# A change to a kernel

A Trainium2 kernel in Tile for eight cores. Each change is traced through the code before it is run; then its result is given, and at the end why.

## The inputs

From the reference program:

~~~python
kernel_name = 'mk_cond_resid_d2_seqx_r8_35dda5'
~~~

The reference program's inputs, by name, type and shape, before any split over the cores:

~~~text
x: bfloat16 [128, 32, 128]
cond_1024: bfloat16 [128, 128]
L0_cond_gate_w: bfloat16 [384, 4]
L0_cond_gate_b: bfloat16 [4]
L0_cond_time_w: bfloat16 [128, 8]
L0_cond_time_b: bfloat16 [8]
L0_cond_ew1: bfloat16 [4, 128, 512]
L0_cond_eb1: bfloat16 [4, 512]
L0_cond_ew2: bfloat16 [4, 512, 128]
L0_cond_eb2: bfloat16 [4, 128]
L0_cond_sw1: bfloat16 [128, 512]
L0_cond_sb1: bfloat16 [512]
L0_cond_sw2: bfloat16 [512, 128]
L0_cond_sb2: bfloat16 [128]
L1_cond_router_W: bfloat16 [256, 8]
L1_cond_router_bias: bfloat16 [8]
L1_cond_w1: bfloat16 [128, 256]
L1_cond_w3: bfloat16 [128, 256]
L1_cond_w2: bfloat16 [256, 128]
L1_cond_W1e: bfloat16 [8, 128, 128]
L1_cond_W2e: bfloat16 [8, 128, 128]
~~~

## The kernel

This version passes the check below.

~~~python
import numpy as np
import ml_dtypes
import concourse.bass as bass
from concourse import mybir
from concourse.replica_groups import get_cc_xor_peer_info
BF = mybir.dt.bfloat16
F32 = mybir.dt.float32
AF = mybir.ActivationFunctionType
OP = mybir.AluOpType
AX = mybir.AxisListType
EI = mybir.EngineType
def input_shard_spec():
    ax = ("core_a", "core_b", "hbm")
    return {"x": (ax, None, None), "cond_1024": (ax, None)}
def _consts():
    P = np.arange(128)
    q, b = P // 16, P % 16
    ident6 = 6.0 * np.eye(128)
    sel = np.zeros((128, 4, 3, 16))
    for j in range(4):
        l = q * 4 + j
        head, wrist = l < 10, (l >= 10) & (l < 20)
        sel[P, j, 0, b] = 1.0
        sel[P, j, 1, b] = ~wrist
        sel[P, j, 2, b] = ~head
    tie = np.tile(np.arange(8) * 2.0**-22, (128, 1))
    return np.concatenate([ident6, sel.reshape(128, 192), tie], axis=1).astype(ml_dtypes.bfloat16)
RNG = {
    0: [(0, 512)], 3: [(0, 512)], 4: [(0, 512)],
    1: [(0, 96), (160, 320), (416, 512)],
    2: [(96, 256), (320, 512)],
}
CUT = {
    0: [(0, 256), (256, 512)],
    1: [(0, 96), (160, 256), (256, 320), (416, 512)],
    2: [(96, 256), (320, 512)],
}
ORDER = [0, 3, 1, 2, 4]
def kernel(tc, ins, outs):
    nc = tc.nc
    out = outs[0]
    g = {k.replace("L0_cond_", "a_").replace("L1_cond_", "b_"): v for k, v in ins.items()}
    cdram = nc.inline_tensor(_consts(), name="kconsts")
    with (
        tc.sbuf_pool(name="w", bufs=1) as wp,
        tc.sbuf_pool(name="s", bufs=1) as sp,
        tc.sbuf_pool(name="hb", bufs=2) as hp,
        tc.sbuf_pool(name="he", bufs=4) as hep,
        tc.psum_pool(name="ph", bufs=3) as ph,
        tc.psum_pool(name="py", bufs=3) as py,
        tc.psum_pool(name="pa", bufs=1) as pa,
        tc.psum_pool(name="pm", bufs=1) as pm,
        tc.manual_schedule(engines={EI.PE, EI.Activation, EI.SP, EI.DVE}),
    ):
        x_tok = sp.tile([128, 4, 128], BF, name="x_tok")
        nc.sync.dma_start(out=x_tok[:].rearrange("p j d -> p (j d)"), in_=g["x"].rearrange("b (q j) d -> q b (j d)", j=4))
        ew1 = [wp.tile([128, 512], BF, name=f"ew1_{e}") for e in range(5)]
        ew2 = [wp.tile([128, 4, 128], BF, name=f"ew2_{e}") for e in range(5)]
        def ld1(eng, e):
            eng.dma_start(out=ew1[e][:], in_=g["a_ew1"][e, :, :] if e < 4 else g["a_sw1"][:, :])
        def ld2(eng, e):
            s = g["a_ew2"][e, :, :] if e < 4 else g["a_sw2"][:, :]
            eng.dma_start(out=ew2[e][:].rearrange("p c d -> p (c d)"), in_=s.rearrange("(p c) d -> p (c d)", c=4))
        cst = wp.tile([128, 328], BF, name="cst")
        ident6 = cst[:, 0:128]
        tie = cst[:, 320:328]
        sel = cst[:, 128:320].rearrange("p (j s) -> p j s", j=4)
        b1h = sp.tile([128, 5, 4], BF, name="b1h")
        b2h = sp.tile([128, 5], BF, name="b2h")
        tc_tok = sp.tile([16, 128], BF, name="tc_tok")
        gw = sp.tile([128, 3, 4], BF, name="gw")
        tw = sp.tile([128, 8], BF, name="tw")
        rw = sp.tile([128, 2, 8], BF, name="rw")
        brow = sp.tile([1, 12], BF, name="brow")
        rb = sp.tile([128, 8], BF, name="rb")
        w1 = wp.tile([128, 256], BF, name="w1")
        w3 = wp.tile([128, 256], BF, name="w3")
        w2 = wp.tile([128, 2, 128], BF, name="w2")
        we1 = wp.tile([128, 8, 128], BF, name="we1")
        we2 = wp.tile([128, 8, 128], BF, name="we2")
        ident = sp.tile([128, 128], BF, name="ident")
        nc.gpsimd.memset(ident[:], 1.0)
        nc.gpsimd.affine_select(out=ident[:], in_=ident[:], compare_op=OP.is_equal, fill=0.0, base=0,
                                pattern=[[-1, 128]], channel_multiplier=1)
        with nc.allow_non_contiguous_dma(reason="small vectors"):
            ld1(nc.scalar, 0)
            nc.sync.dma_start(out=b1h[:, 0:4, :], in_=g["a_eb1"].rearrange("e (p c) -> p e c", c=4))
            ld2(nc.sync, 0)
            nc.sync.dma_start(out=cst[:], in_=cdram[:, :])
            nc.sync.dma_start(out=gw[:], in_=g["a_gate_w"].rearrange("(k d) e -> d k e", k=3))
            ld1(nc.sync, 3)
            nc.sync.dma_start(out=tc_tok[:], in_=g["cond_1024"][:, :])
            ld2(nc.sync, 3)
            for e in (1, 2, 4):
                ld1(nc.sync, e)
                ld2(nc.sync, e)
            nc.sync.dma_start(out=b1h[:, 4, :], in_=g["a_sb1"].rearrange("(p c) -> p c", c=4))
            nc.gpsimd.dma_start(out=tw[:], in_=g["a_time_w"][:, :])
            nc.gpsimd.dma_start(out=brow[:, 0:4], in_=g["a_gate_b"][None, :])
            nc.gpsimd.dma_start(out=brow[:, 4:12], in_=g["a_time_b"][None, :])
            nc.gpsimd.dma_start(out=b2h[:, 0:4], in_=g["a_eb2"].rearrange("e d -> d e"))
            nc.gpsimd.dma_start(out=b2h[:, 4:5], in_=g["a_sb2"][:, None])
            nc.gpsimd.dma_start(out=rw[:], in_=g["b_router_W"].rearrange("(k d) e -> d k e", k=2))
            nc.gpsimd.dma_start(out=rb[:], in_=g["b_router_bias"][None, :].broadcast_to([128, 8]))
            nc.sync.dma_start(out=w1[:], in_=g["b_w1"][:, :])
            nc.sync.dma_start(out=w3[:], in_=g["b_w3"][:, :])
            nc.sync.dma_start(out=we1[:], in_=g["b_W1e"].rearrange("e c h -> c e h"))
            nc.sync.dma_start(out=w2[:].rearrange("p c d -> p (c d)"), in_=g["b_w2"].rearrange("(p c) d -> p (c d)", c=2))
            nc.sync.dma_start(out=we2[:], in_=g["b_W2e"].rearrange("e h c -> h e c"))
        zt = sp.tile([128, 512], BF, name="zt")
        nc.vector.memset(zt[:], 0.0)
        warm = sp.tile([128, 1], F32, name="warm")
        nc.vector.memset(warm[:], 0.0)
        warm2 = sp.tile([128, 1], F32, name="warm2")
        nc.scalar.activation(out=warm2[:], in_=warm[:], func=AF.Gelu_apprx_tanh)
        ebase = sp.tile([16, 4], F32, name="ebase")
        nc.vector.memset(ebase[:], float(np.float32(np.e)))
        zz = sp.tile([16, 8], F32, name="zz")
        nc.vector.memset(zz[:, 4:8], -3e38)
        ones32 = sp.tile([16, 128], F32, name="ones32")
        nc.vector.memset(ones32[:], 1.0)
        pw = ph.tile([128, 512], F32, name="pw", tag="h")
        for n in (512, 512, 512, 512, 192):
            nc.tensor.matmul(pw[:, 0:n], lhsT=zt[:, 0:128], rhs=zt[:, 0:n], start=True, stop=True)
        pt = [ph.tile([128, 2, 8, 16], BF, name="pt", tag="h") for _ in range(2)]
        for j in range(4):
            nc.tensor.transpose(pt[j // 2][:, j % 2, :, :].rearrange("d q b -> d (q b)"), x_tok[:, j, :], ident[:])
        xT = sp.tile([128, 2, 8, 2, 16], BF, name="xT")
        nc.vector.tensor_copy(out=xT[:, 0].rearrange("d q j b -> d j q b"), in_=pt[0][:])
        nc.scalar.copy(out=xT[:, 1].rearrange("d q j b -> d j q b"), in_=pt[1][:])
        xTf = xT[:].rearrange("d h q j b -> d (h q j b)")
        pw2 = ph.tile([128, 512], F32, name="pw2", tag="h")
        nc.tensor.matmul(pw2[:, 0:384], lhsT=zt[:, 0:128], rhs=zt[:, 0:384], start=True, stop=True)
        b1 = sp.tile([128, 5, 4], F32, name="b1")
        nc.vector.tensor_copy(out=b1[:, 0:4, :], in_=b1h[:, 0:4, :])
        b2 = sp.tile([128, 5], F32, name="b2")
        gw32 = sp.tile([128, 3, 4], F32, name="gw32")
        tw32 = sp.tile([128, 8], F32, name="tw32")
        brow32 = sp.tile([1, 12], F32, name="brow32")
        U = [(e, c) for e in ORDER[:4] for c in range(4)] + [(4, u) for u in range(4)]
        NU = len(U)
        pst, hst, yst = {}, {}, {}
        def w1_mm(k):
            e, c = U[k]
            p = ph.tile([128, 512], F32, name="p_h", tag="h")
            pst[k] = p
            if e == 4:
                h, cp = c // 2, c % 2
                for s in range(2):
                    nc.tensor.matmul(p[:, 256 * s:256 * s + 256], lhsT=ew1[4][:, 2 * cp + s::4], rhs=xTf[:, 256 * h:256 * h + 256], start=(s == 0), stop=True, skip_group_check=True)
                return
            o = 0
            for a_, b_ in ([(0, 256), (256, 512)] if k == 0 else RNG[e]):
                nc.tensor.matmul(p[:, o:o + b_ - a_], lhsT=ew1[e][:, c::4], rhs=xTf[:, a_:b_], start=(o == 0), stop=True, skip_group_check=True)
                o += b_ - a_
        def width(e):
            return sum(b_ - a_ for a_, b_ in RNG[e])
        def gelu0(k, s=None):
            e, c = U[k]
            p = pst[k]
            if e not in hst:
                hst[e] = hp.tile([128, 4, 512], BF, name="h", tag="h")
            if e == 4:
                h, cp = c // 2, c % 2
                for s_ in range(2) if s is None else [s]:
                    nc.scalar.activation(out=hst[4][:, 2 * cp + s_, 256 * h:256 * h + 256], in_=p[:, 256 * s_:256 * s_ + 256], func=AF.Gelu_apprx_tanh, bias=b1[:, 4, 2 * cp + s_:2 * cp + s_ + 1])
                return
            n = width(e)
            nc.scalar.activation(out=hst[e][:, c, 0:n], in_=p[:, 0:n], func=AF.Gelu_apprx_tanh, bias=b1[:, e, c:c + 1])
        def w2_mm(k):
            e, c = U[k]
            if e == 4:
                h, cp = c // 2, c % 2
                for s in range(2):
                    cc_ = 2 * cp + s
                    mm(acc_at(256 * h, 256 * h + 256), ew2[4][:, cc_, :], hst[4][:, cc_, 256 * h:256 * h + 256], start=(cc_ == 0), stop=(cc_ == 3))
                return
            if c == 0:
                yst[e] = py.tile([128, 512], F32, name="p_y", tag="y")
            n = width(e)
            nc.tensor.matmul(yst[e][:, 0:n], lhsT=ew2[e][:, c, :], rhs=hst[e][:, c, 0:n], start=(c == 0), stop=(c == 3), skip_group_check=True)
        acc = {}
        def acc_at(a_, b_):
            h = a_ // 256
            if h not in acc:
                acc[h] = (py if h else pa).tile([128, 256], F32, name="acc", tag="y" if h else "a")
            return acc[h][:, a_ - 256 * h:b_ - 256 * h]
        misc = pm.tile([128, 512], F32, name="misc", tag="m")
        pagg, ptc, plg, pgb = misc[:, 0:48], misc[:, 48:64], misc[0:16, 64:76], misc[:, 128:192]
        prt = misc[:, 192:224].rearrange("p (j e) -> p j e", j=4)
        def mm(out, lhsT, rhs, start=False, stop=True):
            nc.tensor.matmul(out, lhsT=lhsT, rhs=rhs, start=start, stop=stop, skip_group_check=True)
        w1_mm(0)
        w1_mm(1)
        for j in range(4):
            mm(pagg, x_tok[:, j, :], sel[:, j, :], start=(j == 0))
        gelu0(0)
        w1_mm(2)
        mm(ptc, tc_tok[:], ident[0:16, 0:16])
        w2_mm(0)
        agg = sp.tile([128, 48], F32, name="agg")
        nc.vector.tensor_scalar(out=agg[:, 0:16], in0=pagg[:, 0:16], scalar1=1.0 / 32, scalar2=None, op0=OP.mult)
        nc.vector.tensor_scalar(out=agg[:, 16:48], in0=pagg[:, 16:48], scalar1=1.0 / 22, scalar2=None, op0=OP.mult)
        nc.vector.tensor_scalar(out=tw32[:], in0=tw[:], scalar1=0.5, scalar2=None, op0=OP.mult)
        nc.vector.tensor_copy(out=gw32[:], in_=gw[:])
        gelu0(1)
        w1_mm(3)
        w2_mm(1)
        th = sp.tile([128, 16], F32, name="th")
        nc.scalar.activation(out=th[:], in_=ptc, func=AF.Tanh, scale=0.5)
        gelu0(2)
        si = sp.tile([128, 16], F32, name="si")
        nc.vector.scalar_tensor_tensor(out=si[:], in0=th[:], scalar=1.0, in1=ptc, op0=OP.add, op1=OP.mult)
        nc.vector.tensor_copy(out=brow32[:, 0:8], in_=brow[:, 0:8])
        nc.vector.tensor_tensor(out=brow32[:, 8:12], in0=brow[:, 8:12], in1=tie[0:1, 0:4], op=OP.subtract)
        w1_mm(4)
        mm(plg[:, 0:12], ones32[0:1, 0:16], brow32[:, 0:12])
        mm(plg[:, 4:12], si[:], tw32[:])
        for k in range(3):
            mm(plg[:, 0:4], agg[:, 16 * k:16 * k + 16], gw32[:, k, :])
        tcr = sp.tile([128, 16, 8], BF, name="tcr")
        nc.vector.tensor_copy(out=tcr[:], in_=ptc.unsqueeze(2).broadcast_to([128, 16, 8]))
        w2_mm(2)
        gelu0(3)
        w1_mm(5)
        w2_mm(3)
        lg = sp.tile([16, 4], F32, name="lg")
        nc.vector.tensor_copy(out=lg[:], in_=plg[:, 0:4])
        z = zz[:, 0:4]
        nc.vector.scalar_tensor_tensor(out=z, in0=plg[:, 4:8], scalar=1.0, in1=lg[:], op0=OP.add, op1=OP.mult)
        nc.vector.tensor_tensor(out=z, in0=z, in1=plg[:, 8:12], op=OP.add)
        m8 = sp.tile([16, 8], F32, name="m8")
        nc.vector.max(out=m8[:], in_=zz[:])
        zs = sp.tile([16, 4], F32, name="zs")
        nc.vector.tensor_scalar(out=zs[:], in0=z, scalar1=m8[:, 0:1], scalar2=None, op0=OP.subtract)
        E4 = sp.tile([16, 4], F32, name="E4")
        nc.gpsimd.tensor_tensor(out=E4[:], in0=ebase[:], in1=zs[:], op=OP.pow)
        nc.vector.tensor_copy(out=b2[:], in_=b2h[:])
        nc.vector.tensor_copy(out=b1[:, 4, :], in_=b1h[:, 4, :])
        xJ = sp.tile([128, 4, 16, 8], BF, name="xJ")
        for h in range(2):
            nc.gpsimd.tensor_copy(out=xJ[:, 2 * h:2 * h + 2].rearrange("d j b q -> d j q b"), in_=xT[:, h].rearrange("d q j b -> d j q b"))
        we = sp.tile([16, 4], F32, name="we")
        ss = sp.tile([16, 2], F32, name="ss")
        nc.vector.scalar_tensor_tensor(out=we[:], in0=z, scalar=m8[:, 1:2], in1=E4[:], op0=OP.is_ge, op1=OP.mult, accum_out=ss[:, 0:1])
        nc.vector.tensor_reduce(out=ss[:, 1:2], in_=E4[:], axis=AX.X, op=OP.add)
        dn = sp.tile([16, 1], F32, name="dn")
        nc.vector.scalar_tensor_tensor(out=dn[:], in0=ss[:, 1:2], scalar=1e-8, in1=ss[:, 0:1], op0=OP.mult, op1=OP.add)
        nc.vector.reciprocal(out=dn[:], in_=dn[:])
        W4 = sp.tile([16, 4, 16], F32, name="W4")
        nc.vector.scalar_tensor_tensor(out=W4[:], in0=we[:].unsqueeze(2).broadcast_to([16, 4, 16]), scalar=dn[:],
                                       in1=ident[0:16, 0:16].unsqueeze(1).broadcast_to([16, 4, 16]), op0=OP.mult, op1=OP.mult)
        gbc = sp.tile([128, 4, 16], F32, name="gbc")
        rbp = sp.tile([128, 8], F32, name="rbp")
        tg = {}
        def gate(e):
            n = width(e)
            tg[e] = hep.tile([128, 512], BF, name="tg", tag="tg")
            nc.vector.scalar_tensor_tensor(
                out=tg[e][:, 0:n].rearrange("p (l b) -> p l b", b=16), in0=yst[e][:, 0:n].rearrange("p (l b) -> p l b", b=16),
                scalar=b2[:, e:e + 1], in1=gbc[:, e, :].unsqueeze(1).broadcast_to([128, n // 16, 16]), op0=OP.add, op1=OP.mult)
        def add_gated(e, h):
            o = 0
            for a_, b_ in CUT[e]:
                if a_ // 256 == h:
                    mm(acc_at(a_, b_), ident[:], tg[e][:, o:o + b_ - a_], stop=False)
                o += b_ - a_
        lo = sp.tile([128, 2, 2, 16, 8], BF, name="lo")
        x1 = sp.tile([128, 2, 2, 16, 8], BF, name="x1")
        x1f = x1[:].rearrange("d h j b q -> d (h j b q)")
        lof = lo[:].rearrange("d h j b q -> d (h j b q)")
        def half(t, h):
            return t[h][:].rearrange("d (q j b) -> d q j b", q=8, j=2)
        def make_x1(h):
            nc.vector.tensor_scalar(out=lo[:, h].rearrange("d j b q -> d q j b"), in0=half(acc, h), scalar1=b2[:, 4:5], scalar2=None, op0=OP.add)
            nc.vector.tensor_tensor(out=x1f[:, 256 * h:256 * h + 256], in0=lof[:, 256 * h:256 * h + 256],
                                    in1=xJ[:].rearrange("d j b q -> d (j b q)")[:, 256 * h:256 * h + 256], op=OP.add)
        p13, u1s, v = {}, {}, {}
        def sh_w(h, which, pool, tag):
            p = pool.tile([128, 2, 256], F32, name="p_sh", tag=tag)
            w = (w1, w3)[which]
            for c in range(2):
                mm(p[:, c, :], w[:, c::2], x1f[:, 256 * h:256 * h + 256], start=(c == 0))
            p13.setdefault(h, []).append(p)
        def sh_tanh(h):
            u1s[h] = hp.tile([128, 2, 256], F32, name="u1", tag="u1")
            nc.scalar.activation(out=u1s[h][:], in_=p13[h][0][:], func=AF.Tanh, scale=0.5)
        def sh_p3(h):
            p13[h].append(hp.tile([128, 2, 256], BF, name="p3s", tag="p3s"))
            nc.scalar.copy(out=p13[h][2][:], in_=p13[h][1][:])
        def sh_a(h):
            v[h] = hp.tile([128, 2, 256], BF, name="v1", tag="v1")
            nc.vector.scalar_tensor_tensor(out=v[h][:], in0=u1s[h][:], scalar=1.0, in1=p13[h][0][:], op0=OP.add, op1=OP.mult)
        def sh_v(h):
            eng = nc.gpsimd if len(p13[h]) == 3 else nc.vector
            eng.tensor_tensor(out=v[h][:], in0=v[h][:], in1=p13[h][-1][:], op=OP.mult)
        def sh_mul(h):
            sh_a(h)
            sh_v(h)
        def rt_mm(h):
            for j in (2 * h, 2 * h + 1):
                mm(prt[:, j, :], lof[:, 128 * j:128 * j + 128], rw[:, 0, :])
        R = [128, 4, 8]
        u4, u2, S, wt, qt, s2, ms, mc, mx = [sp.tile(R, F32, name=n) for n in ("u4", "u2", "S", "wt", "qt", "s2", "ms", "mc", "mx")]
        den, rr, cb = [sp.tile([128, 4], F32, name=n) for n in ("den", "rr", "cb")]
        comb = sp.tile(R, BF, name="comb")
        def per_tok(t):
            return t[:].unsqueeze(2).broadcast_to(R)
        def rt_tanh():
            nc.scalar.activation(out=u4[:], in_=prt, func=AF.Tanh, scale=0.25)
            nc.scalar.activation(out=u2[:], in_=prt, func=AF.Tanh, scale=0.5)
        def rt_a():
            nc.gpsimd.tensor_tensor(out=qt[:], in0=u4[:], in1=u4[:], op=OP.mult)
            nc.gpsimd.tensor_scalar(out=qt[:], in0=qt[:], scalar1=1.0, scalar2=None, op0=OP.add)
            nc.vector.tensor_scalar(out=wt[:], in0=u4[:], scalar1=1.0, scalar2=None, op0=OP.add)
            nc.vector.scalar_tensor_tensor(out=S[:], in0=u2[:], scalar=0.5, in1=rbp[:].unsqueeze(1).broadcast_to(R), op0=OP.mult, op1=OP.add)
            nc.vector.tensor_tensor(out=wt[:], in0=wt[:], in1=wt[:], op=OP.mult)
            for j in range(4):
                nc.vector.max(out=mx[:, j, :], in_=S[:, j, :])
            nc.vector.reciprocal(out=qt[:], in_=qt[:])
            nc.vector.tensor_tensor(out=mc[:], in0=S[:], in1=mx[:, :, 1:2].broadcast_to(R), op=OP.is_ge)
            nc.vector.tensor_tensor(out=s2[:], in0=wt[:], in1=qt[:], op=OP.mult)
            nc.vector.tensor_tensor(out=ms[:], in0=mc[:], in1=s2[:], op=OP.mult)
        def rt_b():
            nc.vector.tensor_reduce(out=den[:], in_=ms[:], axis=AX.X, op=OP.add)
            nc.vector.tensor_scalar(out=rr[:], in0=den[:], scalar1=0.5, scalar2=1e-9, op0=OP.mult, op1=OP.add)
            nc.vector.tensor_scalar(out=cb[:], in0=den[:], scalar1=2e-9, scalar2=None, op0=OP.is_le)
            nc.vector.reciprocal(out=rr[:], in_=rr[:])
            nc.vector.tensor_tensor(out=mc[:], in0=mc[:], in1=per_tok(cb), op=OP.mult)
            nc.vector.tensor_tensor(out=ms[:], in0=ms[:], in1=per_tok(rr), op=OP.mult)
            nc.vector.tensor_tensor(out=comb[:], in0=ms[:], in1=mc[:], op=OP.max)
        gelu0(4)
        w1_mm(6)
        w2_mm(4)
        for k in range(5, 16):
            gelu0(k)
            w1_mm(k + 2)
            if k == 10:
                mm(pgb, ones32[:], W4[:].rearrange("p e b -> p (e b)"))
                nc.vector.tensor_copy(out=gbc[:].rearrange("p e b -> p (e b)"), in_=pgb)
                gate(0)
            w2_mm(k)
            if k == 10:
                nc.vector.scalar_tensor_tensor(out=rbp[:], in0=rb[:], scalar=0.5, in1=tie, op0=OP.add, op1=OP.subtract)
                gate(3)
            if k == 11:
                mm(prt, tcr[:].rearrange("p b q -> p (b q)"), rw[:, 1, :].unsqueeze(1).broadcast_to([128, 4, 8]))
                for j in range(4):
                    mm(prt[:, j, :], xJ[:, j].rearrange("d b q -> d (b q)"), rw[:, 0, :])
            if k == 12:
                gate(1)
                nc.gpsimd.tensor_tensor(out=tg[0][:], in0=tg[0][:], in1=tg[3][:], op=OP.add)
            if k == 15:
                gate(2)
        gelu0(16)
        w1_mm(18)
        w2_mm(16)
        gelu0(17)
        for h in range(2):
            if h:
                w1_mm(19)
                gelu0(18)
                w2_mm(18)
            for e in (1, 2, 0):
                add_gated(e, h)
            if h:
                rt_mm(0)
                sh_w(0, 0, py, "y")
                sh_w(0, 1, py, "y")
                gelu0(19)
                w2_mm(19)
            else:
                w2_mm(17)
            make_x1(h)
        warm4 = sp.tile([128, 1], F32, name="warm4")
        nc.scalar.activation(out=warm4[:], in_=hst[4][:, 3, 511:512], func=AF.Gelu)
        hes, bcs = {}, {}
        oacc = [pa.tile([128, 2, 128], F32, name="oaccA", tag="a"), None]
        def e_w(h, i):
            p = ph.tile([128, 2, 256], F32, name="p_e", tag="h")
            for s in range(2):
                mm(p[:, s, :], we1[:, 2 * i + s, :], x1f[:, 256 * h:256 * h + 256], start=(s == 0))
            hes[h, i] = p
        def e_g(h, i):
            p = hes[h, i]
            he = sp.tile([128, 2, 256], BF, name=f"he{h}{i}")
            nc.scalar.activation(out=he[:], in_=p[:], func=AF.Gelu)
            hes[h, i] = he
        def accum(h, t, rhs, first=False, last=False):
            for j in range(2):
                mm(oacc[h][:, j, :], t[:, 128 * j:128 * j + 128], rhs, start=(first and j == 0), stop=(last and j == 1))
        def bc_mm(h, i, pool=py, tag="y"):
            bc = pool.tile([128, 2, 256], BF, name="bc", tag=tag)
            for s in range(2):
                for j in range(2):
                    nc.tensor.transpose(bc[:, s, 128 * j:128 * j + 128], comb[:, 2 * h + j, 2 * i + s:2 * i + s + 1].broadcast_to([128, 128]), ident[:])
            bcs[h, i] = bc
        def gmul(h, i):
            hg = hep.tile([128, 2, 256], BF, name="hg", tag="hg")
            nc.vector.tensor_tensor(out=hg[:], in0=hes.pop((h, i))[:], in1=bcs[h, i][:], op=OP.mult)
            bcs[h, i] = hg
        def e_acc(h, i):
            hg = bcs.pop((h, i))
            for s in range(2):
                accum(h, hg[:, s, :], we2[:, 2 * i + s, :], last=(i == 3 and s == 1))
        def res_acc(h):
            accum(h, x1f[:, 256 * h:256 * h + 256], ident6, first=True)
        def sh_acc(h):
            for c in range(2):
                accum(h, v[h][:, c, :], w2[:, c, :])
        osb = sp.tile([128, 2, 256], BF, name="osb")
        def evac(h):
            nc.scalar.mul(out=osb[:, h, :], in_=oacc[h][:].rearrange("p j d -> p (j d)"), mul=1.0 / 6)
        def keep_warm(h, n):
            for _ in range(n):
                mm(oacc[h][:].rearrange("p j d -> p (j d)"), zt[:, 0:128], zt[:, 0:256])
        e_w(0, 0)
        e_w(0, 1)
        rt_mm(1)
        rt_tanh()
        e_g(0, 0)
        rt_a()
        rt_b()
        e_w(0, 2)
        res_acc(0)
        sh_tanh(0)
        e_g(0, 1)
        sh_p3(0)
        sh_mul(0)
        sh_w(1, 0, pm, "m")
        keep_warm(0, 3)
        sh_w(1, 1, ph, "h")
        e_g(0, 2)
        sh_tanh(1)
        e_w(0, 3)
        e_g(0, 3)
        e_w(1, 0)
        sh_p3(1)
        e_g(1, 0)
        bc_mm(0, 0)
        gmul(0, 0)
        bc_mm(0, 1)
        gmul(0, 1)
        sh_mul(1)
        e_w(1, 1)
        e_g(1, 1)
        e_acc(0, 0)
        bc_mm(0, 2)
        gmul(0, 2)
        e_acc(0, 1)
        e_w(1, 2)
        e_g(1, 2)
        bc_mm(0, 3)
        gmul(0, 3)
        sh_acc(0)
        e_acc(0, 2)
        e_w(1, 3)
        e_g(1, 3)
        bc_mm(1, 0)
        gmul(1, 0)
        oacc[1] = pm.tile([128, 2, 128], F32, name="oaccB", tag="m")
        res_acc(1)
        bc_mm(1, 1)
        gmul(1, 1)
        e_acc(0, 3)
        evac(0)
        e_acc(1, 0)
        bc_mm(1, 2)
        gmul(1, 2)
        sh_acc(1)
        e_acc(1, 1)
        bc_mm(1, 3)
        gmul(1, 3)
        e_acc(1, 2)
        e_acc(1, 3)
        evac(1)
        every = sp.tile([128, 2, 7, 256], BF, name="every")
        odst = out.rearrange("(r b) (q j) d -> r b q (j d)", r=8, j=4)
        def dst(a_, b_, fs):
            return odst[a_:b_, :, :, fs].rearrange("r b q f -> (b q) r f")
        tot = [sum(bin(get_cc_xor_peer_info(r, r).peer_dma_mask).count("1") for r in rs) for rs in ((1, 2, 3), (4, 5, 6, 7))]
        with tc.collective(replica_groups=[list(range(8))], shared_outs=[every[:]], sems=4) as cc:
            for arm in tc.SwitchCoreId(engines=[EI.Pool, EI.SP], n=128):
                rank = arm.logical % 8
                if rank:
                    peer = get_cc_xor_peer_info(arm.logical, rank, node_id_4=arm.node_id_4)
                    for h in range(2):
                        cc.remote_dma(every[:, h, rank - 1, :], osb[:, h, :], remote_sem=cc.sems[2 * h + (rank > 3)], pid=peer.peer_pid,
                                      routing_id=peer.peer_routing_id, dma_engine_mask=peer.peer_dma_mask)
                else:
                    cc.wait_entry_barrier(synchronizes=[every[:]])
                    for h in range(2):
                        fs = slice(256 * h, 256 * h + 256)
                        nc.sync.dma_start(out=dst(0, 1, fs), in_=osb[:, h:h + 1, :])
                        for n, (a_, b_) in enumerate(((1, 4), (4, 8))):
                            cc.wait_inc(cc.sems[2 * h + n], tot[n], acquire=[every[:, h, a_ - 1:b_ - 1, :]])
                            nc.sync.dma_start(out=dst(a_, b_, fs), in_=every[:, h, a_ - 1:b_ - 1, :])
~~~

## The check

Each version is built for the chip and then run in the instruction-level simulator with its race detector on. The run must end, and the outputs must be finite and agree with the reference within bounds. A version can fail by a data race, a semaphore race, a deadlock, NaN or inf, wrong values, a read of memory that it has not written, or a refusal by the build. The simulator fills memory that was never written with NaN and refuses most reads of bytes that still belong to an earlier tile. Tile gives a tile its slot at its first write; tiles of one tag take their slots in the order in which the code first writes them, while other ready work may be reordered; a deadlock over slots is found when the kernel is built. The race detector takes semaphore waits and drains, with what follows from them, as order. Queue order serves between TensorE's matmuls and transposes, except in the row-tile case below; on another engine it does not order a compute instruction's write after an earlier compute instruction's read, whatever the distance. It also counts as data races, when nothing orders them, two engines on one PSUM bank and 32-partition quadrant, reads included; two matmuls from different row tiles of one tiling mode into one bank and quadrant; and two Pool instructions in which different Q7 cores both read or both write the same 16 partitions, the cores being counted from each operand's start partition. A wait on an engine's compute instruction covers its earlier compute instructions. Most reads of SBUF or PSUM bytes last written under another tensor's name are refused, padding included.

## Change 1, to the kernel above

~~~diff
--- before.py
+++ after.py
@@ -117,6 +117,9 @@
         nc.vector.memset(ebase[:], float(np.float32(np.e)))
         zz = sp.tile([16, 8], F32, name="zz")
         nc.vector.memset(zz[:, 4:8], -3e38)
+        pm1 = sp.tile([1, 32], BF, name="pm1")
+        nc.vector.memset(pm1[:, 0:16], 1.0)
+        nc.vector.memset(pm1[:, 16:32], -1.0)
         ones32 = sp.tile([16, 128], F32, name="ones32")
         nc.vector.memset(ones32[:], 1.0)
         pw = ph.tile([128, 512], F32, name="pw", tag="h")
@@ -131,12 +134,13 @@
         xTf = xT[:].rearrange("d h q j b -> d (h q j b)")
         pw2 = ph.tile([128, 512], F32, name="pw2", tag="h")
         nc.tensor.matmul(pw2[:, 0:384], lhsT=zt[:, 0:128], rhs=zt[:, 0:384], start=True, stop=True)
+        xJ = sp.tile([128, 4, 16, 8], BF, name="xJ")
+        nc.gpsimd.tensor_copy(out=xJ[:, 0:2].rearrange("d j b q -> d j q b"), in_=xT[:, 0].rearrange("d q j b -> d j q b"))
         b1 = sp.tile([128, 5, 4], F32, name="b1")
         nc.vector.tensor_copy(out=b1[:, 0:4, :], in_=b1h[:, 0:4, :])
         b2 = sp.tile([128, 5], F32, name="b2")
         gw32 = sp.tile([128, 3, 4], F32, name="gw32")
         tw32 = sp.tile([128, 8], F32, name="tw32")
-        brow32 = sp.tile([1, 12], F32, name="brow32")
         U = [(e, c) for e in ORDER[:4] for c in range(4)] + [(4, u) for u in range(4)]
         NU = len(U)
         pst, hst, yst = {}, {}, {}
@@ -173,20 +177,22 @@
                 h, cp = c // 2, c % 2
                 for s in range(2):
                     cc_ = 2 * cp + s
-                    mm(acc_at(256 * h, 256 * h + 256), ew2[4][:, cc_, :], hst[4][:, cc_, 256 * h:256 * h + 256], start=(cc_ == 0), stop=(cc_ == 3))
+                    mm(acc_at(256 * h, 256 * h + 256), ew2[4][:, cc_, :], hst[4][:, cc_, 256 * h:256 * h + 256], start=(h not in opened), stop=(cc_ == 3))
+                    opened.add(h)
                 return
             if c == 0:
                 yst[e] = py.tile([128, 512], F32, name="p_y", tag="y")
             n = width(e)
             nc.tensor.matmul(yst[e][:, 0:n], lhsT=ew2[e][:, c, :], rhs=hst[e][:, c, 0:n], start=(c == 0), stop=(c == 3), skip_group_check=True)
-        acc = {}
+        acc, opened = {}, set()
         def acc_at(a_, b_):
             h = a_ // 256
             if h not in acc:
                 acc[h] = (py if h else pa).tile([128, 256], F32, name="acc", tag="y" if h else "a")
             return acc[h][:, a_ - 256 * h:b_ - 256 * h]
         misc = pm.tile([128, 512], F32, name="misc", tag="m")
-        pagg, ptc, plg, pgb = misc[:, 0:48], misc[:, 48:64], misc[0:16, 64:76], misc[:, 128:192]
+        pagg, plg, pgb = misc[:, 0:48], misc[0:16, 64:76], misc[:, 128:192]
+        ptc = py.tile([128, 16], F32, name="ptc", tag="y")[:]
         prt = misc[:, 192:224].rearrange("p (j e) -> p j e", j=4)
         def mm(out, lhsT, rhs, start=False, stop=True):
             nc.tensor.matmul(out, lhsT=lhsT, rhs=rhs, start=start, stop=stop, skip_group_check=True)
@@ -196,7 +202,7 @@
             mm(pagg, x_tok[:, j, :], sel[:, j, :], start=(j == 0))
         gelu0(0)
         w1_mm(2)
-        mm(ptc, tc_tok[:], ident[0:16, 0:16])
+        mm(ptc, tc_tok[:], ident[0:16, 0:16], start=True)
         w2_mm(0)
         agg = sp.tile([128, 48], F32, name="agg")
         nc.vector.tensor_scalar(out=agg[:, 0:16], in0=pagg[:, 0:16], scalar1=1.0 / 32, scalar2=None, op0=OP.mult)
@@ -211,15 +217,12 @@
         gelu0(2)
         si = sp.tile([128, 16], F32, name="si")
         nc.vector.scalar_tensor_tensor(out=si[:], in0=th[:], scalar=1.0, in1=ptc, op0=OP.add, op1=OP.mult)
-        nc.vector.tensor_copy(out=brow32[:, 0:8], in_=brow[:, 0:8])
-        nc.vector.tensor_tensor(out=brow32[:, 8:12], in0=brow[:, 8:12], in1=tie[0:1, 0:4], op=OP.subtract)
         w1_mm(4)
-        mm(plg[:, 0:12], ones32[0:1, 0:16], brow32[:, 0:12])
+        mm(plg[:, 0:12], pm1[:, 0:16], brow[:, 0:12])
+        mm(plg[:, 8:12], pm1[:, 16:32], tie[0:1, 0:4])
         mm(plg[:, 4:12], si[:], tw32[:])
         for k in range(3):
             mm(plg[:, 0:4], agg[:, 16 * k:16 * k + 16], gw32[:, k, :])
-        tcr = sp.tile([128, 16, 8], BF, name="tcr")
-        nc.vector.tensor_copy(out=tcr[:], in_=ptc.unsqueeze(2).broadcast_to([128, 16, 8]))
         w2_mm(2)
         gelu0(3)
         w1_mm(5)
@@ -235,11 +238,11 @@
         nc.vector.tensor_scalar(out=zs[:], in0=z, scalar1=m8[:, 0:1], scalar2=None, op0=OP.subtract)
         E4 = sp.tile([16, 4], F32, name="E4")
         nc.gpsimd.tensor_tensor(out=E4[:], in0=ebase[:], in1=zs[:], op=OP.pow)
+        tcr = sp.tile([128, 16, 8], BF, name="tcr")
+        nc.vector.tensor_copy(out=tcr[:], in_=ptc.unsqueeze(2).broadcast_to([128, 16, 8]))
         nc.vector.tensor_copy(out=b2[:], in_=b2h[:])
         nc.vector.tensor_copy(out=b1[:, 4, :], in_=b1h[:, 4, :])
-        xJ = sp.tile([128, 4, 16, 8], BF, name="xJ")
-        for h in range(2):
-            nc.gpsimd.tensor_copy(out=xJ[:, 2 * h:2 * h + 2].rearrange("d j b q -> d j q b"), in_=xT[:, h].rearrange("d q j b -> d j q b"))
+        nc.gpsimd.tensor_copy(out=xJ[:, 2:4].rearrange("d j b q -> d j q b"), in_=xT[:, 1].rearrange("d q j b -> d j q b"))
         we = sp.tile([16, 4], F32, name="we")
         ss = sp.tile([16, 2], F32, name="ss")
         nc.vector.scalar_tensor_tensor(out=we[:], in0=z, scalar=m8[:, 1:2], in1=E4[:], op0=OP.is_ge, op1=OP.mult, accum_out=ss[:, 0:1])
@@ -263,7 +266,8 @@
             o = 0
             for a_, b_ in CUT[e]:
                 if a_ // 256 == h:
-                    mm(acc_at(a_, b_), ident[:], tg[e][:, o:o + b_ - a_], stop=False)
+                    mm(acc_at(a_, b_), ident[:], tg[e][:, o:o + b_ - a_], start=(h not in opened), stop=False)
+                    opened.add(h)
                 o += b_ - a_
         lo = sp.tile([128, 2, 2, 16, 8], BF, name="lo")
         x1 = sp.tile([128, 2, 2, 16, 8], BF, name="x1")
@@ -320,14 +324,14 @@
             nc.vector.reciprocal(out=qt[:], in_=qt[:])
             nc.vector.tensor_tensor(out=mc[:], in0=S[:], in1=mx[:, :, 1:2].broadcast_to(R), op=OP.is_ge)
             nc.vector.tensor_tensor(out=s2[:], in0=wt[:], in1=qt[:], op=OP.mult)
-            nc.vector.tensor_tensor(out=ms[:], in0=mc[:], in1=s2[:], op=OP.mult)
         def rt_b():
+            nc.vector.scalar_tensor_tensor(out=ms[:], in0=s2[:], scalar=1e-9, in1=mc[:], op0=OP.add, op1=OP.mult)
+            nc.vector.scalar_tensor_tensor(out=s2[:], in0=s2[:], scalar=2.0, in1=mc[:], op0=OP.mult, op1=OP.mult)
             nc.vector.tensor_reduce(out=den[:], in_=ms[:], axis=AX.X, op=OP.add)
-            nc.vector.tensor_scalar(out=rr[:], in0=den[:], scalar1=0.5, scalar2=1e-9, op0=OP.mult, op1=OP.add)
-            nc.vector.tensor_scalar(out=cb[:], in0=den[:], scalar1=2e-9, scalar2=None, op0=OP.is_le)
-            nc.vector.reciprocal(out=rr[:], in_=rr[:])
+            nc.vector.reciprocal(out=rr[:], in_=den[:])
+            nc.vector.tensor_scalar(out=cb[:], in0=den[:], scalar1=4e-9, scalar2=None, op0=OP.is_le)
+            nc.vector.tensor_tensor(out=ms[:], in0=s2[:], in1=per_tok(rr), op=OP.mult)
             nc.vector.tensor_tensor(out=mc[:], in0=mc[:], in1=per_tok(cb), op=OP.mult)
-            nc.vector.tensor_tensor(out=ms[:], in0=ms[:], in1=per_tok(rr), op=OP.mult)
             nc.vector.tensor_tensor(out=comb[:], in0=ms[:], in1=mc[:], op=OP.max)
         gelu0(4)
         w1_mm(6)
@@ -335,13 +339,12 @@
         for k in range(5, 16):
             gelu0(k)
             w1_mm(k + 2)
-            if k == 10:
+            w2_mm(k)
+            if k == 8:
                 mm(pgb, ones32[:], W4[:].rearrange("p e b -> p (e b)"))
                 nc.vector.tensor_copy(out=gbc[:].rearrange("p e b -> p (e b)"), in_=pgb)
+                nc.vector.scalar_tensor_tensor(out=rbp[:], in0=rb[:], scalar=0.5, in1=tie, op0=OP.add, op1=OP.subtract)
                 gate(0)
-            w2_mm(k)
-            if k == 10:
-                nc.vector.scalar_tensor_tensor(out=rbp[:], in0=rb[:], scalar=0.5, in1=tie, op0=OP.add, op1=OP.subtract)
                 gate(3)
             if k == 11:
                 mm(prt, tcr[:].rearrange("p b q -> p (b q)"), rw[:, 1, :].unsqueeze(1).broadcast_to([128, 4, 8]))
@@ -356,22 +359,20 @@
         w1_mm(18)
         w2_mm(16)
         gelu0(17)
-        for h in range(2):
-            if h:
-                w1_mm(19)
-                gelu0(18)
-                w2_mm(18)
-            for e in (1, 2, 0):
-                add_gated(e, h)
-            if h:
-                rt_mm(0)
-                sh_w(0, 0, py, "y")
-                sh_w(0, 1, py, "y")
-                gelu0(19)
-                w2_mm(19)
-            else:
-                w2_mm(17)
-            make_x1(h)
+        for e in (1, 2, 0):
+            add_gated(e, 0)
+        w2_mm(17)
+        make_x1(0)
+        w1_mm(19)
+        gelu0(18)
+        for e in (1, 2, 0):
+            add_gated(e, 1)
+        w2_mm(18)
+        rt_mm(0)
+        gelu0(19)
+        sh_w(0, 0, py, "y")
+        w2_mm(19)
+        make_x1(1)
         warm4 = sp.tile([128, 1], F32, name="warm4")
         nc.scalar.activation(out=warm4[:], in_=hst[4][:, 3, 511:512], func=AF.Gelu)
         hes, bcs = {}, {}
@@ -416,6 +417,7 @@
                 mm(oacc[h][:].rearrange("p j d -> p (j d)"), zt[:, 0:128], zt[:, 0:256])
         e_w(0, 0)
         e_w(0, 1)
+        sh_w(0, 1, py, "y")
         rt_mm(1)
         rt_tanh()
         e_g(0, 0)
@@ -423,54 +425,55 @@
         rt_b()
         e_w(0, 2)
         res_acc(0)
+        e_g(0, 1)
         sh_tanh(0)
-        e_g(0, 1)
+        sh_w(1, 0, pm, "m")
+        e_w(0, 3)
+        keep_warm(0, 2)
+        e_g(0, 2)
+        e_w(1, 0)
+        e_g(0, 3)
         sh_p3(0)
         sh_mul(0)
-        sh_w(1, 0, pm, "m")
-        keep_warm(0, 3)
-        sh_w(1, 1, ph, "h")
-        e_g(0, 2)
-        sh_tanh(1)
-        e_w(0, 3)
-        e_g(0, 3)
-        e_w(1, 0)
-        sh_p3(1)
+        e_w(1, 1)
         e_g(1, 0)
+        e_w(1, 2)
+        e_g(1, 1)
         bc_mm(0, 0)
         gmul(0, 0)
         bc_mm(0, 1)
         gmul(0, 1)
-        sh_mul(1)
-        e_w(1, 1)
-        e_g(1, 1)
         e_acc(0, 0)
+        sh_tanh(1)
+        e_w(1, 3)
+        e_g(1, 2)
         bc_mm(0, 2)
         gmul(0, 2)
+        sh_a(1)
         e_acc(0, 1)
-        e_w(1, 2)
-        e_g(1, 2)
+        sh_w(1, 1, ph, "h")
+        sh_p3(1)
+        sh_v(1)
+        e_g(1, 3)
         bc_mm(0, 3)
         gmul(0, 3)
+        e_acc(0, 2)
         sh_acc(0)
-        e_acc(0, 2)
-        e_w(1, 3)
-        e_g(1, 3)
         bc_mm(1, 0)
         gmul(1, 0)
+        e_acc(0, 3)
+        evac(0)
         oacc[1] = pm.tile([128, 2, 128], F32, name="oaccB", tag="m")
         res_acc(1)
         bc_mm(1, 1)
         gmul(1, 1)
-        e_acc(0, 3)
-        evac(0)
         e_acc(1, 0)
         bc_mm(1, 2)
         gmul(1, 2)
-        sh_acc(1)
         e_acc(1, 1)
         bc_mm(1, 3)
         gmul(1, 3)
+        sh_acc(1)
         e_acc(1, 2)
         e_acc(1, 3)
         evac(1)
~~~

### Trace

1. Hunks in order.
- New `pm1` [1,32] BF: +1 in 0:16, -1 in 16:32, by DVE memset.
- `xJ` half 0 is copied on Pool right after `xT`; `brow32` is gone.
- `w2_mm` for e=4 and `add_gated` take `start=(h not in opened)`.
- `ptc` leaves `misc` for its own tile, pool `py`, tag "y", first matmul `start=True`.
- `plg` bias comes from two bf16 matmuls on `pm1`, `brow`, `tie`.
- `tcr` moves after `E4`; `xJ` half 1 stays late.
- `rt_a`/`rt_b`: the 1e-9 term is folded into `ms`.
- `pgb`, `gbc`, `rbp`, `gate(0)`, `gate(3)` move from k=10 to k=8, after `w2_mm(8)`.
- The h loop is unrolled, with `add_gated(e, 1)` before `w2_mm(18)`, and `sh_w(0, 1)` after `e_w(0, 1)`.
- The tail is reordered over tags "h", "y", "m".

2. `ptc` and tag "y" (3 slots). First writes: ptc, y0, y3, y1, y2, acc1, psh00, psh01, bc00, bc01, bc02, bc03, bc10 and so on. Does y1 block for ever? y1 is first written by `w2_mm(8)`. It takes ptc's slot, released after `th`, `si` and `tcr`. `tcr` stands on DVE after `zs`, which needs only the `plg` matmuls, all earlier on PE than `w2_mm(8)`. No cycle.

3. y2 at `w2_mm(12)` needs `gate(0)`, now at k=8. That gate needs `gbc`, from `pgb`, from `W4`, from `E4` on Pool; PE has everything for these before k=8. `gate(3)` needs `yst[3]`, complete at `w2_mm(7)`. acc1 takes y3's slot after `gate(3)`. psh00 takes y1's after `gate(1)` (k=12), psh01 y2's after `gate(2)` (k=15). All are earlier in their queues.

4. bc00 takes acc1's slot after `make_x1(1)`. bc01 takes psh00's, whose readers are `sh_tanh(0)` and `sh_a(0)`; on DVE `sh_a(0)` precedes `gmul(0, 0)`, so PE's `bc_mm(0, 1)` waits on nothing behind it. bc02 takes psh01's, read by `sh_p3(0)`, on ACT after `e_g(0, 3)`; he03's matmul e03 is well before bc02. bc03 needs `gmul(0, 0)`, bc10 `gmul(0, 1)`, bc11 `gmul(0, 2)`. Closed.

5. Tag "h". w1 unit 18 takes unit 15's slot, 19 takes 16's, e00 17's, e01 18's, e02 19's. Then e03 needs `e_g(0, 0)`, e10 `e_g(0, 1)`, e11 `e_g(0, 2)`, e12 `e_g(0, 3)`, e13 `e_g(1, 0)`, psh11 `e_g(1, 1)`. ACT order: rt_tanh, e_g00, e_g01, sh_tanh0, e_g02, e_g03, sh_p3(0), e_g10, e_g11, sh_tanh1, e_g12, sh_p3(1), e_g13. Does any ACT item wait on a PE item behind that slot? sh_tanh1 needs `sh_w(1, 0)`, issued before e03. sh_p3(1) needs psh11, which follows `e_acc(0, 1)`, which needs `gmul(0, 1)`, he01 and bc01, none of it behind sh_p3(1) on ACT. No cycle.

6. Tag "m": misc, psh10, oaccB. psh10 waits for the last `prt` reader, `rt_tanh`, traced earlier. oaccB, first written by `res_acc(1)`, waits for `sh_tanh(1)` and `sh_a(1)`. `sh_a(1)` sits on DVE after `gmul(0, 2)`, whose bc02 precedes on PE. Tag "a": oaccA waits for `make_x1(0)`. Tag "hg" has 4 slots: `gmul(1, 0)` needs `e_acc(0, 0)`, earlier. Closed.

7. `opened`. h=0: `w2_mm(16)` is (4,0); cc_=0 starts and adds 0, cc_=1 accumulates; the gated pieces and cc_ 2, 3 add. h=1: the first write is `add_gated(1, 1)`, piece (256,320), start True on columns 0:64. Are columns 64:256 then stale? The Trainium skill's PSUM page says `first_mm` clears the bits over the whole bank in the written quadrants, and a matmul without it overwrites where the bit is clear. M=128 writes all quadrants. So (416,512), then e=2's (320,512), then e=0's full half overwrite or add correctly; `w2_mm(18)` and `w2_mm(19)` have `start` False and add. The sum is complete before `make_x1(1)`.

8. `misc` bits. `pagg`'s j=0 start clears the bank; plg, pgb and prt first land on clear bits and overwrite, then add. No second start is issued there. The removed ptc columns 48:64 are not read under `misc` any more. `ptc` with `start=True` covers its 16 columns and all 128 partitions; only those are read.

9. New `plg` matmuls. `pm1[:, 0:16]` [1,16] against `brow[:, 0:12]` [1,12] gives out [16,12], both bf16 at partition 0. The second adds -tie on 8:12. `brow` is written by both gpsimd DMAs (0:4, 4:12), `tie` by the `cst` DMA, `pm1` by memset. tie values 0, 1, 2, 3 times 2^-22 are exact in bf16. Row tile: K=1 at partition 0, as the f32 matmul it replaces; both new ones share one row tile, and the following K=128 matmuls are not another row tile of the same tiling mode. The sum bias - tie is the former value. The fp32 `si`/`tw32` pair stays unmixed.

10. `rt_b` algebra. Before: ms/(0.5·den+1e-9) = 2·mc·s2/(den0+2e-9). After: den = sum of mc·(s2+1e-9) = den0+2e-9 for two selected experts; `s2` becomes 2·s2·mc; the ratio agrees. The threshold 2e-9 on den0 becomes 4e-9 on den. `ms` is computed before `s2` is overwritten, and `s2` before `mc` is changed. Could den be zero? At least two entries have mc=1, so den is about 2e-9 or more. The three-or-more case is excluded by the tie offsets in `rbp` except where rounding joins them, and there the eps is negligible beside s2.

11. List order in Python. `p13[0]` = [psh00, psh01] before `sh_p3(0)`, which appends index 2; `sh_v(0)` sees length 3 and uses Pool on SBUF `p3s`, not PSUM. `p13[1]` has psh10 when `sh_tanh(1)` and `sh_a(1)` read index 0, then psh11, then p3s before `sh_v(1)`. Does any `gmul` find a PSUM `hes` entry? Each `e_g(h, i)` is traced before its `gmul`: e_g13 before gmul13, e_g12 before gmul12, e_g03 before gmul03. So DVE has one PSUM input, the bc.

12. Accumulation in oacc. `res_acc` starts each; `keep_warm(0, 2)` follows `res_acc(0)` and adds zeros. `sh_acc(0)` precedes `e_acc(0, 3)`, which stops; `sh_acc(1)` precedes `e_acc(1, 3)`. All i=0..3 appear for both halves, before their `evac`.

13. Other moved accesses. `tcr` and both `xJ` halves are ready before k=11's `prt` matmuls by dependence. `rbp` at k=8 precedes `rt_a`. `rt_mm(0)` reads `lo` half 0 after `make_x1(0)`. `warm4` reads `hst[4][:, 3, 511:512]`, written by `gelu0(19)`. All Pool operands here start at partition 0, so cores keep their own partitions. Bank collisions: `ptc`'s PE, ACT and DVE accesses are same-tile dependences, which are tracked.

14. Weighing. No fault was found. The riskiest new access is the half-1 accumulator opened by a 64-column gated piece; `start=(h not in opened)` with the bank-wide bit clear closes it. Next is ptc's slot under tag "y", closed by `tcr` being traced before `w2_mm(8)`. The forecast is a pass.

Verdict before the run: it passes the check (chance of passing: 88 in 100).

### Result

The version passed the check.

## Why change 1 passed

A near version read memory that it had not written, or went out of bounds:

~~~text
concourse.bass_interp.WorkerFailure: Worker process crashed during simulation: 1 (exit code 1), 2 (exit code 1), 3 (exit code 1), 4 (exit code 1), 5 (exit code 1), 6 (exit code 1), 7 (exit code 1), 8 (exit code 1)
Worker 1 raised RuntimeError: Attempt to read data for psum tensor acc_410 (id: 32) accessed memory that's potentially conflicting with
- p_y_305 (line 183, id: 15)
(The other workers' errors are in this exception's `raised`, and on stderr.)
~~~

From that version to this one:

~~~diff
--- before.py
+++ after.py
@@ -178,5 +178,6 @@
                 for s in range(2):
                     cc_ = 2 * cp + s
-                    mm(acc_at(256 * h, 256 * h + 256), ew2[4][:, cc_, :], hst[4][:, cc_, 256 * h:256 * h + 256], start=(cc_ == 0), stop=(cc_ == 3))
+                    mm(acc_at(256 * h, 256 * h + 256), ew2[4][:, cc_, :], hst[4][:, cc_, 256 * h:256 * h + 256], start=(h not in opened), stop=(cc_ == 3))
+                    opened.add(h)
                 return
             if c == 0:
@@ -184,5 +185,5 @@
             n = width(e)
             nc.tensor.matmul(yst[e][:, 0:n], lhsT=ew2[e][:, c, :], rhs=hst[e][:, c, 0:n], start=(c == 0), stop=(c == 3), skip_group_check=True)
-        acc = {}
+        acc, opened = {}, set()
         def acc_at(a_, b_):
             h = a_ // 256
@@ -266,5 +267,6 @@
             for a_, b_ in CUT[e]:
                 if a_ // 256 == h:
-                    mm(acc_at(a_, b_), ident[:], tg[e][:, o:o + b_ - a_], stop=False)
+                    mm(acc_at(a_, b_), ident[:], tg[e][:, o:o + b_ - a_], start=(h not in opened), stop=False)
+                    opened.add(h)
                 o += b_ - a_
         lo = sp.tile([128, 2, 2, 16, 8], BF, name="lo")
~~~

The order change could most easily have broken the half-1 accumulator. `add_gated(e, 1)` now runs before `w2_mm(18)`, so the first matmul into `acc[1]` is the gated piece (256, 320), on columns 0:64. By slot count, that tile takes the tag "y" slot that `yst[3]` used, where matmuls have left the written bits set. `start=(h not in opened)` makes this piece the opener. By the skill page on PSUM, `first_mm` clears the bits of the whole 2 KiB bank in the quadrants written. M = 128 covers all four, so (416, 512), (320, 512) and e = 0's piece overwrite or add correctly. `w2_mm(18)` finds h in `opened` and adds.

The near version differs only in these lines: the gated pieces had no `start`, and `w2_mm` used `start=(cc_ == 0)`. Its first gated matmul into `acc[1]` would therefore add onto the old bytes. The message reports exactly such a read, of `acc_410` over `p_y_305` (likely `yst[3]`, by slot count). The deciding rule, that a matmul without `first_mm` accumulates where the bit is set, is the skill page's; the refusal of the old tile's bytes is the message's. A later `start` at `w2_mm(18)` would also have discarded the gated sum (not run).

On a chip. No chip run of this version is shown, and a pass in the simulator leaves that open.

The trace in hindsight. The forecast was right. Step 7 decided it, asking whether columns 64:256 stay stale after a 64-column opener and closing that with the bank-wide clear; step 3 had already placed `acc[1]` in y3's slot. The pass settles that the slot orders of steps 2 to 6 met no deadlock when the kernel was built and, for the simulator, the regrouped `rt_b` sums of step 10. Step 9's remark that the K=128 matmuls "are not another row tile of the same tiling mode" is asserted without a quoted line.

To carry over. When matmuls into one PSUM accumulator that has a bank to itself are reordered, check that the matmul now issued first, and only that one, carries `start`, even if it writes only some of the bank's columns, and that it covers all the quadrants the accumulator uses.
